# A change to a kernel

A Trainium2 kernel in raw Bass. Each change is traced through the code before it is run; then its result is given, and at the end why.

## The inputs

From the reference program:

~~~python
kernel_name = 'mk_adaln_ffn_d1_seqx_r4_66b874'
~~~

The reference program's inputs, by name, type and shape:

~~~text
x: float32 [4, 512, 512]
cond_2048: float32 [4, 512]
L0_cond_W_emb: float32 [512, 1024]
L0_cond_b_emb: float32 [1024]
L0_cond_g_norm: float32 [512]
L0_cond_W_qkv: float32 [512, 1536]
L0_cond_g_q: float32 [32]
L0_cond_g_k: float32 [32]
L0_cond_W_out: float32 [512, 512]
L0_ffn_ln1_w: float32 [512]
L0_ffn_ln2_w: float32 [512]
L0_ffn_kv_d_w: float32 [512, 128]
L0_ffn_q_d_w: float32 [512, 128]
L0_ffn_k_u_w: float32 [128, 256]
L0_ffn_v_u_w: float32 [128, 512]
L0_ffn_q_u_w: float32 [128, 256]
L0_ffn_rope_k_w: float32 [512, 256]
L0_ffn_rope_q_w: float32 [128, 256]
L0_ffn_o_w: float32 [512, 512]
L0_ffn_sh_gate: float32 [512, 256]
L0_ffn_sh_up: float32 [512, 256]
L0_ffn_sh_down: float32 [256, 512]
L0_ffn_r_gate: float32 [7, 512, 256]
L0_ffn_r_up: float32 [7, 512, 256]
L0_ffn_r_down: float32 [7, 256, 512]
L0_ffn_router_w: float32 [512, 7]
L0_ffn_router_b: float32 [7]
~~~

## The kernel

This version passes the check below. Parts that the changes do not touch are left out, as marked.

~~~python
from contextlib import ExitStack
import math
import numpy as np
import concourse.bass as bass
from concourse import mybir
F32 = mybir.dt.float32
F32R = mybir.dt.float32r
I32 = mybir.dt.int32
ALU = mybir.AluOpType
ACT = mybir.ActivationFunctionType
AX = mybir.AxisListType
P = 128
B, S, D = 4, 512, 512
NT, NC = S // P, D // P
H, DH = 16, 32
RD = DH // 2
# ... lines 17 to 20 left out
HPG, NG = P // DH, H * DH // P
SCALE = float(DH) ** -0.5
SCALING = 8.0
EPS_COND, EPS_FFN = 1e-6, 1e-5
NEG = -1e30
MAGIC = 0x5F3759DF
XSTACK = 3 * DH
NSTK = 8
VW = DH + 1
NPR = H // 2
HALF = P // 2
OW = HALF + VW
STEPS_P = 2 * NT
NB = 2 * B
STEPS_H = H * NT
NSTEPS = NB * STEPS_H
# ... lines 37 to 42 stand in the diff
def normalize(j):
# ... lines 44 to 55 stand in the diff
        for m, key in zip(steps, keys):
            at.setdefault(m, []).append(key)
    each = lambda kind, b, n: [(kind, b, x) for x in range(n)]
    turns = lambda b, g: [("turn", b, g, c) for c in "kq"]
    hscales = lambda b, g: [("hscale", b, g, c) for c in "kq"]
    if i >= 0:
        put((5,), [("back", i, NPR - 1)])
        put((8,), [("turn_o", i, NC - 1)])
        put((23, 27, 31, 35) if phase(j) == 1 else (25, 29, 33, 37), each("out", i, NT))
        if phase(i) == 2:
            put((26, 30, 34, 38), each("square2", i, NT))
            put((39, 40, 41, 42), each("norm2", i, 4))
            put((43, 44, 45, 46), each("scale2", i, NT))
# ... lines 69 to 78 stand in the diff
            put((m + 3, m + 5), turns(0, g))
    if j < NB and phase(j) == 1:
        for n, m in enumerate((17, 18, 20, 21, 23, 24, 26, 27) if k == 0 else (3, 5, 7, 11, 13, 15, 19, 21)):
            put((m, m + 2), [("qk", j, n), ("hsum", j, n)])
        put((30, 31, 32, 33) if k == 0 else (24, 25, 26, 27), each("hnorm", j, 4))
        put((26, 30, 33, 39) if k == B - 2 else (39, 47, 55, 59), each("v", j, NT))
        for g in range(NG):
            late = 3 if k == 0 and g == 0 else 0
            put((28, 29) if g == 0 and k else (33, 34) if g == 0 else (30 + 8 * g, 31 + 8 * g), hscales(j, g))
            put((32 + 8 * g + late, 34 + 8 * g + late), turns(j, g))
    elif j < NB:
        put((2, 5), [("kv_d", j), ("q_d", j)])
        for n in range(2 * NT):
            put((9 + 2 * n, 10 + 2 * n), [("qk", j, n), ("rope", j, n)])
        put((27, 31, 35, 39), each("v", j, NT))
        for g in range(NG):
            put((32 + 8 * g, 34 + 8 * g), turns(j, g))
    if after < NB:
        square, norm, scale = normalize(after)
        put((40, 41, 42, 43), square)
        put((44, 45, 46, 47), norm)
        put((51, 52, 53, 54), scale)
        put((60, 61, 62, 63), each("x", after, NC))
    put(range(13, 64, STEPS_P), each("back", k, NPR - 1))
    put((38, 46, 57), each("turn_o", k, NC - 1))
    if k == 0:
        put(range(40, 40 + NC), [("wo1", n) for n in range(NC)])
    if k == B - 2:
        put(range(57, 64), [("w2", n) for n in range(7)])
    if k == B:
        put(range(59, 63), [("wo2", n) for n in range(4)])
    if k == NB - 1:
        put((16,), [("upto", k)])
        put(range(50, 50 + NC + NI), [("ws", n) for n in range(NC + NI)])
# ... lines 113 to 118 left out
def head_step(M):
    k, m = divmod(M, STEPS_H)
    p, n = divmod(m, STEPS_P)
    return k, 2 * p + n % 2, n // 2
def max_turn(M):
    p, m = divmod(M + LEAD - STEPS_P - 1, STEPS_P)
    return p if m == 0 and 0 < p < NB * NPR else None
def loads_at(m):
    if m % STEPS_P:
        return ()
    q = m // STEPS_P + 3
    return (q // NPR, q % NPR),
def pair_done(M):
    m = M - (STEPS_P - 1) - LAG - 1
    return m // STEPS_P if m >= 0 and m % STEPS_P == 0 else None
IN_ORDER = list(FIRST) + [("max", 0)]
for M_ in range(NSTEPS):
    IN_ORDER += [("max", max_turn(M_))] if max_turn(M_) else []
    IN_ORDER += BESIDE[M_ // STEPS_H].get(M_ % STEPS_H, [])
IN_ORDER += AFTER
def numbered(kinds):
    return {key: n for n, key in enumerate(x for x in IN_ORDER if kinds(x))}
RING_NO = numbered(lambda x: x[0] in ("max", "x", "qk", "v", "turn", "kv_d", "q_d", "back", "turn_o", "out", "x2", "router", "upto"))
VALUE_NO = numbered(lambda x: x[0] in ("x", "turn") and x[1] < B and x[-1] != "k")
HI_NO = numbered(lambda x: x[0] in ("kv_d", "q_d", "turn_o", "x2") or x[0] in ("x", "turn") and x not in VALUE_NO)
NV = len(VALUE_NO)
# ... lines 145 to 157 left out
class Ring:
# ... lines 159 to 164 left out
    def bank(self, m):
        return self.banks[self.item(m) % self.n]
    def wait_free(self, eng, m):
        m = self.item(m)
        if m >= self.n:
            eng.wait_ge(self.free[m % self.n], m // self.n)
    def wait_full(self, eng, m):
        m = self.item(m)
        eng.wait_ge(self.full[m % self.n], m // self.n + 1)
    def wait_read(self, eng, m):
        m = self.item(m)
        eng.wait_ge(self.free[m % self.n], m // self.n + 1)
    def filled(self, ins, m):
        ins.then_inc(self.full[self.item(m) % self.n], 1)
    def cleared(self, ins, m):
        ins.then_inc(self.free[self.item(m) % self.n], 1)
def build(nc, x_d, cond_d, wemb_d, bemb_d, gnorm_d, wqkv_d, gq_d, gk_d, wout_d, ln1_d, ln2_d, kvd_d,
# ... lines 182 to 184 left out
    x1_s = dram("x1_s", (B, P, NT, D))
    acc_s = dram("acc_s", (B * S + SPARE, D))
    acc2_s = dram("acc2_s", (B * S + SPARE, D))
    x2_s = dram("x2_s", (B * S + SPARE, D))
    by_batch = lambda t: t[0:B * S].rearrange("(b t p) n -> b p t n", t=NT, p=P)
    split_s = dram("split_s", (NG, P, 4, S))
    with ExitStack() as ctx:
        sem = lambda name: ctx.enter_context(nc.semaphore(name))
        psum = ctx.enter_context(nc.psum_tensor("psum", [P, 8, 512], F32))
# ... lines 194 to 222 left out
        qk = heads_("qk", [P, NT, 2 * D])
        xt = heads_("xt", [P, NT, D])
        assert heads_.where == TILES_AT + TILES_SIZE
        tiles = Strip(TILES_AT)
        xg = tiles("tile_rows", [P, 2, D])
# ... lines 228 to 230 left out
        yb = tiles("tile_y", [P, 2, D])
        assert tiles.where == TILES_AT + TILES_SIZE
        first = Strip(WEIGHTS_AT)
        w1h, w1l = first("w1_hi", [P, NC, 3 * D], F32R), first("w1_lo", [P, NC, 3 * D], F32R)
        w1_raw = at("w1_raw", first.where - 4 * NC * 3 * D, [P, NC, 3 * D])
        o1h, o1l = first("wout_hi", [P, NC, D], F32R), first("wout_lo", [P, NC, D], F32R)
        o1_raw = at("wout_raw", first.where - 4 * NC * D, [P, NC, D])
# ... lines 238 to 242 left out
        o2h, o2l = second("wo_hi", [P, NC, D], F32R), second("wo_lo", [P, NC, D], F32R)
        o2_raw = at("wo_raw", second.where - 4 * NC * D, [P, NC, D])
        res = second("res", [P, NT, D])
        ln2row = second("ln2_row", [P, D])
        assert second.where <= first.where
        rest = Strip(first.where)
        split = rest("split", [P, 4, S], F32R)
# ... lines 250 to 252 left out
        stack = rest("stack", [P, 2, NSTK, S], F32R)
# ... lines 254 to 257 left out
        yt = rest("yt", [P, NT, D])
# ... lines 259 to 262 left out
        wemb = at("w_emb", rest.where - 4 * (NT * 2 * H + S + 2 * NC * S), [P, NC, 2 * D])
# ... lines 264 to 293 left out
        sum2, sum1 = final("second_sums", [P, B, NT, D]), final("first_sums", [P, B, NT, D])
# ... lines 295 to 301 left out
        w1_hi, w1_lo = sem("w1_hi_ready"), sem("w1_lo_ready")
# ... lines 303 to 308 left out
        v_ok, v_hi, v_lo = sem("value_ready"), sem("value_hi"), sem("value_lo")
        qk_ok = sem("qk_copied")
        hsq, hsum = sem("head_squares"), sem("head_square_sums")
        h_sc = sem("heads_scaled")
        rot_in, rot, rot_add = sem("rotary_inputs"), sem("rotary_terms"), sem("rotary_added")
        k_st, q_st = sem("split_k_stored"), sem("split_q_stored")
        stack_ld, rows_ld = [sem(f"stack_loaded{i}") for i in range(4)], [sem(f"max_rows_loaded{i}") for i in range(2)]
# ... lines 316 to 319 left out
        ring = Ring("ring", sem, (0, 1), RING_NO)
# ... lines 321 to 339 left out
        STEP_CONST, STEP_FIRST, STEP_COUNTED, STEP_PLACED, STEP_SLOTS, STEP_CHUNK = 11, 19, 29, 41, 47, 3
        HI_SLOT = ((0, 1, 0), (0, 1, 1), (0, 1, 2), (1, 3, 0), (2, 3, 1), (3, 3, 2), (4, 2, 0), (4, 2, 1), (5, 2, 2),
                   (5, 4, 0), (6, 4, 1), (6, 4, 2), (7, 5, 0), (7, 5, 1), (8, 5, 2), (8, 6, 0), (9, 6, 1), (9, 6, 2),
                   (13, 0, 0), (13, 0, 1), (13, 0, 2))
        POOL_SLOT = {(1, 2): 1, (3, 0): 2, (3, 1): 2, (3, 2): 3, (2, 0): 4, (2, 1): 5, (2, 2): 6, (4, 0): 7, (4, 1): 8,
                     (4, 2): 9, (5, 0): 10, (5, 1): 11, (5, 2): 12, (6, 0): 13, (6, 1): 14}
        TABLE_MID, TABLE_LATE = {8: (0,), 9: (2,), 10: (3,), 11: (5,), 12: (6, 7)}, {8: (1,), 10: (4,)}
        CHUNKS = 2 * B
        def step_chunk(n):
            return STEP_SLOTS + (n + 1) * STEP_CHUNK
        CONSTANTS, MEMORY = 8, 4
        def before(key, kind):
            return sum(x[0] == kind for x in IN_ORDER[:IN_ORDER.index(key)])
# ... lines 353 to 364 stand in the diff
                    for a in range(2):
                        wait_stack(sp, NPR * (j - 1) + 2 * g + a)
                sp.dma_start(split_s[g][:, 2:4], split[:, 2:4, :].bitcast(F32)).then_inc(k_st, 16)
            def store_q(j, g):
                if j < B:
                    sp.wait_ge(v_lo, VALUE_NO["turn", j, g, "q"] + 1)
                else:
                    ring.wait_read(sp, ("turn", j, g, "q"))
                sp.dma_start(split_s[g][:, 0:2], split[:, 0:2, :].bitcast(F32)).then_inc(q_st, 16)
            def load_pair(k, q):
                p = NPR * k + q
                if p >= 4:
                    sk.wait_full(sp, STEPS_P * (p - 4) + STEPS_P - 1)
                src = split_s[q // 2].rearrange("(h p) c t -> p c h t", p=DH)
                heads, at_ = slice(q % 2 * 2, q % 2 * 2 + 2), p % 4 * 2
                for n, (stored, parts) in enumerate(((k_st, (2, 2, 3)), (q_st, (0, 1, 0)))):
                    sp.wait_ge(stored, 16 * split_no(k, q // 2))
# ... lines 382 to 387 stand in the diff
                sp.dma_start(stack[XSTACK:XSTACK + 1, 0, at_:at_ + 2, :].bitcast(F32).rearrange("a h (t c) -> a (h t) c", c=P),
                             mrow[DH * (p % 2):DH * (p % 2) + 2 * NT, :].bitcast(F32)).then_inc(rows_ld[p % 2], 16)
            def load_x(j):
                if j:
                    ring.wait_full(sp, ("x", j - 1, NC - 1))
                if j < B:
                    src = x_d[j].rearrange("(t p) n -> p t n", p=P)
                else:
                    src = x1_s[j - B]
                    sp.wait_ge(y1_st, 16 * (j - B + 1))
                sp.dma_start(xt[:, :, :], src).then_inc(x_ld, 16)
            def store_x1(i):
                for t in (NT - 2, NT - 1):
# ... lines 401 to 420 left out
            for row, src in ((32, gq_d), (33, gk_d)):
                sp.dma_start(vrow[row:row + 1, :].rearrange("a (h d) -> a h d", d=DH),
                             src.rearrange("(a d) -> a d", a=1).unsqueeze(1).broadcast_to([1, HPG, DH])).then_inc(v_ld, 16)
            load_x(0)
            for n in range(2):
                sp.dma_start(wemb[:, 2 * n:2 * n + 2, :],
                             wemb_d.rearrange("(k p) n -> p k n", p=P)[:, 2 * n:2 * n + 2]).then_inc(wemb_ld, 16)
            for c in range(NC):
                sp.dma_start(w1_raw[:, c, :], wqkv_d[c * P:(c + 1) * P, :]).then_inc(w1_ld[c // 2], 16)
            sp.dma_start(rope[:, 0], cos_d.rearrange("(t p) r -> p t r", p=P)).then_inc(v2_ld, 16)
            sp.dma_start(rope[:, 1], sin_d.rearrange("(t p) r -> p t r", p=P)).then_inc(v2_ld, 16)
            sp.dma_start(rwt[:, :, 0:NR], rw_d.rearrange("(c p) e -> p c e", p=P)).then_inc(v2_ld, 16)
            sp.dma_start(rb[:, 0:NR], rb_d.rearrange("(a e) -> a e", a=1).broadcast_to([P, NR])).then_inc(v2_ld, 16)
            sp.dma_start(o1_raw[:, :, :], wout_d.rearrange("(c p) n -> p c n", p=P)).then_inc(o1_ld, 16)
# ... lines 435 to 446 stand in the diff
                for m in range(STEPS_H):
                    if max_turn(k * STEPS_H + m) is not None:
                        place_rows(max_turn(k * STEPS_H + m))
                    for key in BESIDE[k].get(m - 2, ()):
                        if key[0] == "turn":
                            {"k": store_k, "q": store_q}[key[3]](*key[1:3])
                    for next_, q in loads_at(m):
                        if k + next_ < NB and (k or m):
                            load_pair(k + next_, q)
                    if i >= B and m == 14:
                        load_residuals(i)
                    if m == (22 if k == 0 else 6) and k + 2 < NB:
                        load_x(k + 2)
# ... lines 460 to 474 left out
                    if k == B and m == 54:
                        ring.wait_full(sp, ("out", B - 1, NT - 1))
                        sp.dma_start(o2_raw[:, :, :], ow_d.rearrange("(c p) n -> p c n", p=P)).then_inc(o2_ld, 16)
                        sp.dma_start(ln2row[:, :], ln2_d.rearrange("(a n) -> a n", a=1).broadcast_to([P, D])).then_inc(o2_ld, 16)
# ... lines 479 to 524 left out
            last2 = max(r for r in range(NROUTED) if to_second(r))
            sp.wait_ge(y_added[1], 16 * (last2 // 2 + 1))
            sp.wait_ge(y_mm, NSHARED)
            for b in range(B - 1):
                sp.dma_start(sum2[:, b], by_batch(acc2_s)[b]).then_inc(sum2_ld, 16)
            sp.wait_ge(y_mm, NTILES)
            sp.dma_start(sum2[:, B - 1], by_batch(acc2_s)[B - 1]).then_inc(sum2_ld, 16)
            for q in range(2):
                sp.wait_ge(y_added[q], 16 * (NROUTED // 2))
            for b in range(B):
                sp.dma_start(sum1[:, b], by_batch(acc_s)[b]).then_inc(sum_ld[b], 16)
            for b in range(B):
                sp.wait_ge(summed, NT * (b + 1))
                sp.dma_start(out_d[b].rearrange("(t p) n -> p t n", p=P), sum1[:, b]).then_inc(out_st, 16)
# ... lines 539 to 547 stand in the diff
                return last
            def turn(key, src):
                ring.wait_free(pe, key)
# ... lines 551 to 560 stand in the diff
                return [(xh[:, c, t * P:(t + 1) * P], xl[:, c, t * P:(t + 1) * P]) for c in range(NC)]
            def o_tokens(t):
                return [(oh[:, c, t * P:(t + 1) * P], ol[:, c, t * P:(t + 1) * P]) for c in range(NC)]
            def w1(at_, n):
                return [(w1h[:, c, at_:at_ + n], w1l[:, c, at_:at_ + n]) for c in range(NC)]
            def w2(at_, n):
                return w2h[:, at_:at_ + n], w2l[:, at_:at_ + n]
            def w2d(at_, n):
                return [w2(W2_D + c * 512 + at_, n) for c in range(NC)]
            def latent(n, t):
                return kqh[:, n, t * P:(t + 1) * P], kql[:, n, t * P:(t + 1) * P]
            def beside(key):
                kind, j, *at_ = key
                if kind == "x":
                    c, = at_
                    if c == 0:
                        pe.wait_ge(x_n, NT * (j + 1))
                    turn(key, lambda t: xt[:, t, c * P:(c + 1) * P])
                elif kind == "kv_d":
                    for c in (NC - 2, NC - 1):
                        ring.wait_read(pe, ("x", j, c))
                    if j == B:
                        pe.wait_ge(w2_lo, len(W2_CUT))
                    product(key, w2d(0, P), chans())
                elif kind == "q_d":
                    product(key, w2d(P, P), chans())
# ... lines 587 to 597 stand in the diff
                                ring.wait_read(pe, (x, j))
                        product(key, [latent(1, t)], [w2(W2_Q, 512)])
                    else:
                        ring.wait_free(pe, key)
                        three(psum[:, ring.bank(key), 0:256], [latent(0, t)], [w2(W2_KU, 256)])
                        ring.filled(three(psum[:, ring.bank(key), 256:512], tokens(t), w2d(256, 256)), key)
                elif kind == "v":
                    t, = at_
                    if j < B:
                        product(key, tokens(t), w1(2 * D, D))
                    else:
                        product(key, [latent(0, t)], [w2(W2_VU, 512)])
                elif kind == "turn":
                    g, c = at_
                    if j < B:
                        pe.wait_ge(h_sc, 2 * NG * j + 2 * g + (1 if c == "k" else 2))
                    elif g == 0 and c == "k":
                        pe.wait_ge(rot_add, 2 * NT * (j - B + 1))
                    col = (D if c == "k" else 0) + g * P
                    turn(key, lambda t: qk[:, t, col:col + P])
                elif kind == "back":
# ... lines 619 to 621 left out
                    for t in range(NT):
                        last = nc.tensor.transpose(psum[:, ring.bank(key), t * P:t * P + OW],
                                                   ev[0:OW, p % 2, t * P:(t + 1) * P], ident[0:OW, 0:OW])
                    ring.filled(last, key)
                elif kind == "turn_o":
# ... lines 627 to 629 left out
                    turn(key, lambda t: oc[:, c % 2, t, :])
                elif kind == "out":
# ... lines 632 to 640 left out
                    product(key, o_tokens(t), [(wo[:, c, :], wl_[:, c, :]) for c in range(NC)])
                elif kind == "x2":
# ... lines 643 to 645 left out
                    turn(key, lambda t: res[:, t, c * P:(c + 1) * P])
                elif kind == "upto":
                    ring.wait_free(pe, key)
                    bank = ring.bank(key)
                    nc.tensor.matmul(psum[:, bank, 0:P], ones[:, :], below[:, :], start=True, stop=True)
                    ring.filled(nc.tensor.matmul(psum[:, bank, P:P + 1], below[:, :], ones[:, 0:1], start=True, stop=True), key)
                elif kind == "router":
                    if at_[0] == 0:
# ... lines 654 to 658 left out
                        last = three(psum[0:NE, ring.bank(key), :], [(rwh[:, c, :], rwl[:, c, :]) for c in range(NC)], chans())
                    else:
                        ring.wait_read(pe, ("router", j, 0))
                        ring.wait_free(pe, key)
                        for t in range(NT):
                            last = nc.tensor.transpose(psum[:, ring.bank(key), t * NE:(t + 1) * NE],
                                                       junk[0:NE, t * P:(t + 1) * P], ident[0:NE, 0:NE])
                    ring.filled(last, key)
            def scores(M):
                k, h, t = head_step(M)
                if M % STEPS_P == 0:
                    wait_stack(pe, M // STEPS_P)
# ... lines 671 to 673 left out
                bank = sq.bank(M)
                st = stack[0:XSTACK, :, h % NSTK]
                last = nc.tensor.matmul(psum[:, bank, 0:n], st[:, 0, t * P:(t + 1) * P], st[:, 1, 0:n],
                                        start=True, stop=not causal)
                if causal:
                    last = nc.tensor.matmul(psum[:, bank, t * P:n], mask[:, :], identr[:, :], start=False, stop=True)
                sq.filled(last, M)
            def turn_max(p):
                key = ("max", p)
                ring.wait_free(pe, key)
                for m in (STEPS_P - 2, STEPS_P - 1):
                    sq.wait_read(pe, STEPS_P * p + m)
                ring.filled(nc.tensor.transpose(psum[0:2 * NT, ring.bank(key), 0:P], nmax[:, p % 2, :], ident[:, :]), key)
            def scores_t(M):
                k, h, t = head_step(M)
                if M % STEPS_P == 0:
                    p = M // STEPS_P
# ... lines 691 to 694 left out
                bank = sk.bank(M)
                st = stack[0:XSTACK + 1, :, h % NSTK]
                last = nc.tensor.matmul(psum[:, bank, lo:S], st[:, 1, t * P:(t + 1) * P], st[:, 0, lo:S],
                                        start=True, stop=not causal)
                if causal:
                    last = nc.tensor.matmul(psum[:, bank, lo:lo + P], identr[:, :], mask[:, :], start=False, stop=True)
                sk.filled(last, M)
            def pv(M):
                k, h, t = head_step(M)
                p, side = M // STEPS_P, h % 2 * HALF
                if M % STEPS_P == 0:
# ... lines 706 to 711 left out
                nc.tensor.matmul(psum[side:side + VW, o.bank(p), lo:S], vals[k % 2][:, t, h, :], probs[:, M % NX, lo:S],
                                 start=(t == 0), stop=(t == NT - 1)).then_inc(pv_mm, 1)
            pe.wait_ge(c_ok, CONSTANTS)
            pe.wait_ge(v_ld, 6 * 16)
            nc.tensor.transpose(psum[:, 2, 0:34], vrow[0:34, :], ident[0:34, 0:34]).then_inc(vT, 1)
            pe.wait_ge(step, 1)
            pe.wait_ge(wemb_ld, 32)
            for m in range(2 * NC):
                for c in range(NC):
                    last = nc.tensor.matmul(psum[:, 3, m * B:(m + 1) * B], wemb[:, c, m * P:(m + 1) * P],
                                            vcol[:, c:16:4], start=(c == 0), stop=(c == NC - 1))
            last.then_inc(mod_mm, 1)
            for key in FIRST:
                if key in RING_NO:
                    beside(key)
            pe.wait_ge(r_ok, 2)
# ... lines 728 to 734 stand in the diff
                if M < NSTEPS:
                    if max_turn(M) is not None:
                        turn_max(max_turn(M))
                    scores_t(M)
                if (M - LAG) % GROUP == GROUP - 1 and M > LAG:
                    for n in range(GROUP):
                        pv(M - LAG - GROUP + 1 + n)
                if M < NSTEPS:
                    for key in BESIDE[M // STEPS_H].get(M % STEPS_H, ()):
                        if key in RING_NO:
                            beside(key)
            def tile_turn(i):
                if i in ROUTED:
# ... lines 748 to 834 left out
            for s in range(NTILES):
# ... lines 836 to 845 left out
                for n in TABLE_MID.get(s, ()):
# ... lines 847 to 851 left out
                for n in TABLE_LATE.get(s, ()):
# ... lines 853 to 860 left out
        def _(act):
            def copy(out, src):
                return nc.scalar.activation(out, src, ACT.Copy)
            def bank_of(key):
                ring.wait_full(act, key)
                return psum[:, ring.bank(key), :]
            def hi_of(key, out):
                copy(out, bank_of(key)).then_inc(hi_ok, 1)
            def hi_of_value(key, out):
                n = VALUE_NO[key]
                act.wait_ge(v_ok, n + 1)
                copy(out, vs[:, n % 2, :]).then_inc(v_hi, 1)
            def beside(key):
                kind, j, *at_ = key
                if kind == "square":
# ... lines 876 to 883 left out
                elif kind == "square2":
# ... lines 885 to 889 left out
                    act.wait_ge(x_sq, before(key, "square"))
# ... lines 891 to 906 left out
                elif kind == "qk":
                    n, = at_
                    t, c = divmod(n, 2)
                    if j < B:
                        ring.cleared(copy(qk[:, t, c * D:(c + 1) * D], bank_of(key)), key)
                    else:
                        bank = bank_of(key)
                        copy(qk[:, t, c * D:(c + 1) * D].rearrange("p (h d) -> p h d", d=DH)[:, :, 0:RD],
                             bank[:, 0:H * RD].rearrange("p (h d) -> p h d", d=RD)).then_inc(qk_ok, 1)
                        n += 2 * NT * (j - B)
                        if n >= 2:
                            act.wait_ge(rot, n - 1)
                        ring.cleared(copy(rp[:, c, :], bank[:, H * RD:]), key)
                elif kind == "v":
                    t, = at_
                    if j >= 2:
                        act.wait_ge(pv_mm, STEPS_H * (j - 1))
# ... lines 924 to 931 stand in the diff
                        hi_of(key, split[:, {"q": 0, "k": 2}[c], :])
                elif kind == "turn_o":
                    c, = at_
                    if j == 0 and c == 0:
                        act.wait_ge(spare_set, 3 * 16)
                    if j and c == 0:
                        ring.wait_full(act, ("out", j - 1, NT - 1))
                    hi_of(key, oh[:, c, :])
            def max_rows(p):
                key = ("max", p)
                ring.cleared(copy(mrow[DH * (p % 2):DH * (p % 2) + 2 * NT, :], bank_of(key)[0:2 * NT, 0:P]), key)
            def pair_out(p):
                act.wait_ge(pv_mm, STEPS_P * (p + 1))
                if p >= 2:
                    ring.wait_full(act, ("back", *divmod(p - 2, NPR)))
                o.cleared(copy(ev[0:OW, p % 2, :], psum[0:OW, o.bank(p), :]), p)
# ... lines 948 to 961 left out
                    copy(o2h[:, n, :], o2_raw[:, n, :]).then_inc(o2_hi, 1)
                else:
                    act.wait_ge(es_ld, 48)
                    copy(esh[:, n, :], es_raw[:, n, :]).then_inc(es_hi, 1)
            act.wait_ge(vT, 1)
            for t in range(NT):
                beside(FIRST[t])
            act.wait_ge(c_ok, CONSTANTS)
            copy(identr[:, :], ident[:, :]).then_inc(r_ok, 1)
            copy(mask[:, :], vs[:, 0, 0:P]).then_inc(r_ok, 1)
            act.wait_ge(m_ok, MEMORY)
            for c in range(NC):
                act.wait_ge(w1_ld[c // 2], 32)
# ... lines 975 to 981 stand in the diff
            for M in range(NSTEPS):
                k, m = divmod(M, STEPS_H)
                sk.wait_full(act, M)
                if M >= NX:
                    act.wait_ge(pv_mm, M - NX + 1)
                lo = head_step(M)[2] * P if phase(k) == 2 else 0
                sk.cleared(nc.scalar.activation(probs[:, M % NX, lo:S], psum[:, sk.bank(M), lo:S], ACT.Exp, scale=SCALE), M)
                if pair_done(M) is not None:
                    pair_out(pair_done(M))
                if max_turn(M) is not None:
                    max_rows(max_turn(M))
                for key in BESIDE[k].get(m, ()):
                    if key[0] in ("wo1", "w2", "wo2", "ws"):
# ... lines 995 to 1025 left out
            def shared_out(i):
# ... lines 1027 to 1030 left out
                nc.scalar.activation(yb[:, q, :], psum[:, YB, :], ACT.Copy, scale=1.0 / SCALING).then_inc(y_out, 1)
# ... lines 1032 to 1037 left out
            for s in range(NTILES):
# ... lines 1039 to 1054 left out
                if s == CHOOSE_SLOT - 1:
                    act.wait_ge(lg_ok, B)
                    nc.scalar.activation(tied[:, :, :], logits[:, :, :], ACT.Exp, scale=-1.0).then_inc(g_exp, 1)
# ... lines 1058 to 1060 left out
        def _(pool):
# ... lines 1062 to 1074 left out
            def lo_of_value(key, hi, out):
                n = VALUE_NO[key]
                pool.wait_ge(v_hi, n + 1)
                nc.gpsimd.tensor_tensor(out, vs[:, n % 2, :], hi.bitcast(F32), ALU.subtract).then_inc(v_lo, 1)
            def beside(key):
# ... lines 1080 to 1083 left out
                elif kind == "turn" and j < B and at_[1] == "q":
                    lo_of_value(key, split[:, 0, :], split[:, 1, :])
                elif kind == "qk" and j < B:
# ... lines 1087 to 1090 left out
                    if n >= 2:
                        pool.wait_ge(hsum, n - 1)
                    if at_[0] == 0:
                        pool.wait_ge(v_lo, sum(x in VALUE_NO for x in IN_ORDER[:IN_ORDER.index(key)]))
                    src = qk[:, t, c * D:(c + 1) * D]
                    nc.gpsimd.tensor_tensor(vs[:, n % 2, :], src, src, ALU.mult).then_inc(hsq, 1)
                elif kind == "rope":
# ... lines 1098 to 1102 left out
                    nc.gpsimd.tensor_tensor(
                        qk[:, t, c * D:(c + 1) * D].rearrange("p (h d) -> p h d", d=DH)[:, :, RD:DH],
# ... lines 1105 to 1111 left out
            def weights(key):
                kind, n = key
                if kind == "wo1":
                    pool.wait_ge(o1_hi, n + 1)
                    nc.gpsimd.tensor_tensor(o1l[:, n, :], o1_raw[:, n, :], o1h[:, n, :].bitcast(F32),
                                            ALU.subtract).then_inc(o1_lo, 1)
                elif kind == "w2":
                    at_, width = W2_CUT[n]
                    pool.wait_ge(w2_hi, n + 1)
                    nc.gpsimd.tensor_tensor(w2l[:, at_:at_ + width], w2_raw[:, at_:at_ + width],
                                            w2h[:, at_:at_ + width].bitcast(F32), ALU.subtract).then_inc(w2_lo, 1)
                elif kind == "wo2":
                    pool.wait_ge(o2_hi, n + 1)
                    nc.gpsimd.tensor_tensor(o2l[:, n, :], o2_raw[:, n, :], o2h[:, n, :].bitcast(F32),
                                            ALU.subtract).then_inc(o2_lo, 1)
                else:
# ... lines 1128 to 1137 stand in the diff
            for n in range(NC):
                d = o1_raw[:, n, n * P:(n + 1) * P]
                nc.gpsimd.tensor_tensor(d, d, ident[:, :], ALU.add).then_inc(o1_id, 1)
            for k in range(NB):
                for m in range(STEPS_H):
                    for key in BESIDE[k].get(m, ()):
                        if key[0] in ("wo1", "w2", "wo2", "ws"):
                            weights(key)
                        else:
                            beside(key)
            for t in range(NT):
                beside(("out", LAST, t))
            def split_expert(e, c):
                pool.wait_ge(er_hi, 3 * EXPERT_ORDER.index(e) + c + 1)
                nc.gpsimd.tensor_tensor(erl[:, e, 2 * c:2 * c + 2, :], ew_raw[e][:, 2 * c:2 * c + 2, :],
                                        erh[:, e, 2 * c:2 * c + 2, :].bitcast(F32), ALU.subtract).then_inc(er_lo, 1)
# ... lines 1154 to 1192 left out
        def _(dve):
# ... lines 1194 to 1216 left out
            def lo_of(key, hi, out):
                dve.wait_ge(hi_ok, HI_NO[key] + 1)
                ring.cleared(V.tensor_tensor(out, psum[:, ring.bank(key), :], hi.bitcast(F32), ALU.subtract), key)
            def value(key, s1, s2):
                n = VALUE_NO[key]
                ring.wait_full(dve, key)
                if n >= 2:
                    dve.wait_ge(v_lo, n - 1)
                src = psum[:, ring.bank(key), :]
# ... lines 1226 to 1231 left out
            def beside(key):
                kind, j, *at_ = key
                if kind == "norm":
# ... lines 1235 to 1237 left out
                    rsqrt_part(k, sst[:, :], rst[:, 0, :], rst[:, 1, :], 1.0 / D, EPS_COND if j < B else EPS_FFN)
                elif kind == "scale":
# ... lines 1240 to 1253 left out
                elif kind == "hsum":
# ... lines 1255 to 1258 left out
                    V.tensor_reduce(ssh[:, t, c * H:(c + 1) * H], vs[:, n % 2, :].rearrange("p (h d) -> p h d", d=DH),
                                    AX.X, ALU.add).then_inc(hsum, 1)
                elif kind == "hnorm":
                    k, = at_
                    if k == 0:
                        dve.wait_ge(hsum, 2 * NT * (j + 1))
                    rsqrt_part(k, ssh[:, :, :].rearrange("p t h -> p (t h)"), rsh[:, 0, :], rsh[:, 1, :], 1.0 / DH, EPS_COND)
                elif kind == "hscale":
                    g, c = at_
                    col = (D if c == "k" else 0) + g * P
                    x = qk[:, :, col:col + P].rearrange("p t (h d) -> p t h d", d=DH)
                    r = rsh[:, 0, :].rearrange("p (t x) -> p t x", t=NT)[:, :, col // DH:col // DH + HPG]
                    V.tensor_tensor(x, x, r.unsqueeze(3).broadcast_to([P, NT, HPG, DH]), ALU.mult).then_inc(h_sc, 1)
                elif kind == "rope":
                    n, = at_
                    t, c = divmod(n, 2)
                    ring.wait_read(dve, ("qk", j, n))
# ... lines 1276 to 1278 left out
                    else:
                        dve.wait_ge(v_lo, NV)
# ... lines 1281 to 1288 left out
                elif kind == "turn":
# ... lines 1290 to 1292 left out
                    else:
                        n = {"q": 0, "k": 2}[c]
                        lo_of(key, split[:, n, :], split[:, n + 1, :])
# ... lines 1296 to 1298 left out
                elif kind == "back":
                    p, = at_
                    ring.wait_full(dve, key)
                    src = psum[:, ring.bank(key), :].rearrange("p (t a d) -> p t a d", a=2, d=HALF)
                    r = rden[:, p % 2]
                    link(V.reciprocal(r, src[:, :, :, DH]))
                    to = oc[:, p // 2 % 2, :, p % 2 * 2 * DH:(p % 2 + 1) * 2 * DH].rearrange("p t (a d) -> p t a d", d=DH)
                    ring.cleared(V.tensor_tensor(to, src[:, :, :, 0:DH], r.unsqueeze(3).broadcast_to([P, NT, 2, DH]),
                                                 ALU.mult), key)
                elif kind == "out":
                    t, = at_
                    ring.wait_full(dve, key)
                    if j < B:
                        if t == 0:
                            dve.wait_ge(y1_st, 16 * j)
                        ring.cleared(V.tensor_copy(yt[:, t, :], psum[:, ring.bank(key), :]), key)
                    else:
                        if t == 0:
                            dve.wait_ge(r_ld, 32 * (j - B + 1))
                        ring.cleared(V.tensor_tensor(res[:, t, :], psum[:, ring.bank(key), :], res[:, t, :], ALU.add), key)
                elif kind == "norm2":
# ... lines 1320 to 1322 left out
                    rsqrt_part(k, sst2[:, :], rst2[:, 0, :], rst2[:, 1, :], 1.0 / D, EPS_FFN)
# ... lines 1324 to 1331 left out
                elif kind == "upto":
                    ring.wait_full(dve, key)
                    bank = ring.bank(key)
                    glink(V.tensor_copy(upto[:, :], psum[:, bank, 0:P]))
                    glink(V.tensor_scalar(tok1[:, :], upto[:, 0:B * NT], float(P), 1.0, ALU.mult, ALU.add))
                    glink(V.tensor_scalar(spare1[:, :], psum[:, bank, P:P + 1], float(B * S + 1), None, ALU.add))
                    glink(V.tensor_tensor(tok1[:, :], tok1[:, :], psum[:, bank, P:P + 1].broadcast_to([P, B * NT]), ALU.add))
# ... lines 1339 to 1346 left out
                elif kind == "router":
                    ring.wait_full(dve, key)
                    if at_[0] == 0:
                        ring.cleared(V.tensor_copy(junk[0:NE, :], psum[0:NE, ring.bank(key), :]), key)
                    else:
                        V.tensor_tensor(logits[:, (j - B) * NT:(j - B + 1) * NT, :],
                                        psum[:, ring.bank(key), 0:NT * NE].rearrange("p (t e) -> p t e", e=NE),
# ... lines 1354 to 1356 left out
            def maximum(M):
                k, h, t = head_step(M)
                sq.wait_full(dve, M)
                n = (t + 1) * P if phase(k) == 2 else S
                c = h % 2 * NT + t
                sq.cleared(V.tensor_reduce(nmax[:, M // STEPS_P % 2, c:c + 1], psum[:, sq.bank(M), 0:n], AX.X, ALU.max,
                                           negate=True), M)
            for n in range(2):
                V.memset(vals[n][:, :, :, :], 1.0).then_inc(m_ok, 1)
            V.memset(stack[XSTACK:XSTACK + 1, 1, :, :].bitcast(F32), 1.0).then_inc(m_ok, 1)
            V.memset(psum[DH:HALF, o.banks[0], :], 0.0).then_inc(m_ok, 1)
            dve.wait_ge(vT, 1)
            link(V.tensor_copy(vcol[:, 0:34], psum[:, 2, 0:34]))
            link(V.tensor_tensor(gqk[:, :], vcol[:, 32:33], vcol[:, 33:34], ALU.mult))
            link(V.memset(rwt[:, :, NR:NE], 0.0))
# ... lines 1372 to 1392 stand in the diff
                maximum(M)
            for M in range(NSTEPS):
                if M + LEAD < NSTEPS:
                    maximum(M + LEAD)
                if M < NSTEPS:
                    k, m = divmod(M, STEPS_H)
                    for key in BESIDE[k].get(m, ()):
                        if key[0] == "w2":
                            n = key[1]
                            if n < NC:
                                dve.wait_ge(w2_ld, 7 * 16)
                                w = w2_raw[:, n * 512:(n + 1) * 512]
                                V.tensor_scalar(w, w, vcol[:, 28 + n:29 + n], None, ALU.mult).then_inc(w2_sc, 1)
                        elif key[0] not in ("wo1", "wo2", "ws"):
                            beside(key)
            def lo_of_x(i):
                dve.wait_ge(x_hi, i + 1)
                V.tensor_tensor(xtl[:, i % 2].rearrange("p c t -> p (c t)"), psum[:, XB[i % 2], :],
                                xth[:, i % 2].rearrange("p c t -> p (c t)").bitcast(F32), ALU.subtract).then_inc(x_lo, 1)
# ... lines 1412 to 1417 left out
            def lo_of_h(i):
                q = i % 2
                dve.wait_ge(h_hi, i + 1)
                V.tensor_tensor(htl[:, q].rearrange("p n t -> p (n t)"), psum[:, HB, q * INNER:(q + 1) * INNER],
                                hth[:, q].rearrange("p n t -> p (n t)").bitcast(F32), ALU.subtract).then_inc(h_lo, 1)
# ... lines 1423 to 1455 left out
            def weigh_and_place():
# ... lines 1457 to 1462 left out
                glink(V.tensor_tensor(payload[:, :, :, 2], wtop[:, :, :], payload[:, :, :, 1], ALU.subtract))
# ... lines 1464 to 1516 left out
            def split_expert(e, c):
                dve.wait_ge(er_hi, 3 * EXPERT_ORDER.index(e) + c + 1)
                V.tensor_tensor(erl[:, e, 2 * c:2 * c + 2, :], ew_raw[e][:, 2 * c:2 * c + 2, :],
                                erh[:, e, 2 * c:2 * c + 2, :].bitcast(F32), ALU.subtract).then_inc(er_lo2, 1)
# ... lines 1521 to 1607 left out
def kernel(**inputs):
# ... lines 1609 to 1622 left out
    args.append(nc.dram_tensor("out_dram", (B, S, D), F32, kind="ExternalOutput").ap())
# ... lines 1624 to 1626 left out
~~~

## The check

Each version is built for the chip and then run in the instruction-level simulator with its race detector on. The run must end, and the outputs must be finite and agree with the reference within bounds. A version can fail by a data race, a semaphore race, a deadlock, NaN or inf, wrong values, a read of memory that it has not written, or a refusal by the build. The simulator fills memory that was never written with NaN and refuses most reads of bytes that still belong to an earlier tile.

## Change 1, to the kernel above

~~~diff
--- before.py
+++ after.py
@@ -37,6 +37,7 @@
 LEAD = 14
 LAG = 2
 GROUP = 4
+DIRECT = 2
 NX = 2 * GROUP
 def phase(k):
     return 1 if k < B else 2
@@ -44,12 +45,13 @@
     return ([("square", j, t) for t in range(NT)], [("norm", j, n) for n in range(4)], [("scale", j, t) for t in range(NT)])
 def before_heads(j):
     keys = [key for part in normalize(j) for key in part] + [("x", j, c) for c in range(NC)]
+    square, norm, scale = normalize(j + 1)
     for n in range(2 * NT):
         keys += [("qk", j, n)] + ([("hsum", j, n - 1)] if n else [])
-    keys += [("hsum", j, 2 * NT - 1)] + [("v", j, t) for t in range(NT)] + [("hnorm", j, n) for n in range(4)]
-    for g in range(2):
-        keys += [("hscale", j, g, c) for c in "kq"] + [("turn", j, g, c) for c in "kq"]
-    return keys
+        keys += {2: square, 5: norm, 6: scale}.get(n, [])
+    keys += [("hsum", j, 2 * NT - 1)] + [("hnorm", j, n) for n in range(4)] + [("hscale", j, 0, c) for c in "kq"]
+    keys += [("v", j, t) for t in range(NT - 1)] + [("turn", j, 0, c) for c in "qk"] + [("v", j, NT - 1)]
+    return keys + [("hscale", j, 1, c) for c in "kq"] + [("turn", j, 1, c) for c in "qk"]
 def beside_heads(k):
     i, j, after, at = k - 1, k + 1, k + 2, {}
     def put(steps, keys):
@@ -69,10 +71,6 @@
             put((47, 49, 51, 53), each("x2", i, NC))
             put((55, 59), each("router", i, 2))
     if k == 0:
-        square, norm, scale = normalize(j)
-        put((4, 5, 6, 7), square)
-        put((8, 8, 9, 9), norm)
-        put((10, 10, 11, 11), scale)
         put((12, 13, 15, 16), each("x", j, NC))
         for g, m in ((2, 1), (3, 9)):
             put((m, m + 1), hscales(0, g))
@@ -353,12 +351,12 @@
         W2_D, W2_KU, W2_Q, W2_VU = 0, 2048, 2304, 2816
         W2_CUT = [(n * 512, 512) for n in range(6)] + [(3072, 256)]
         def wait_stack(eng, p):
-            eng.wait_ge(stack_ld[p % 4], 96 * (p // 4 + 1))
+            eng.wait_ge(stack_ld[p % 4], 96 * (p // 4 + 1) + 96)
         block = ctx.enter_context(nc.Block())
         @block.sync
         def _(sp):
             def split_no(j, g):
-                return NG * j + g + 1
+                return NG * j + g + 1 - DIRECT
             def store_k(j, g):
                 ring.wait_read(sp, ("turn", j, g, "k"))
                 if j:
@@ -382,6 +380,18 @@
                     for role, c in enumerate(parts):
                         sp.dma_start(stack[DH * role:DH * role + DH, 1 - n, at_:at_ + 2, :].bitcast(F32),
                                      src[:, c, heads, :]).then_inc(stack_ld[p % 4], 16)
+            def load_direct(p):
+                g = p // 2
+                for n, parts in ((1, (0, 1, 0)), (0, (2, 2, 3))):
+                    if n:
+                        sp.wait_ge(v_lo, VALUE_NO["turn", 0, g, "q"] + 1)
+                    else:
+                        ring.wait_read(sp, ("turn", 0, g, "k"))
+                    for role, c in enumerate(parts):
+                        for h in range(2):
+                            at_ = (2 * p + h) % HPG * DH
+                            sp.dma_start(stack[DH * role:DH * role + DH, 1 - n, 2 * p + h, :].bitcast(F32),
+                                         split[at_:at_ + DH, c, :].bitcast(F32)).then_inc(stack_ld[p], 16)
             def place_rows(p):
                 ring.wait_read(sp, ("max", p))
                 at_ = p % 4 * 2
@@ -435,12 +445,9 @@
             sp.wait_ge(c_ok, CONSTANTS)
             for t_ in (acc_s, acc2_s, x2_s):
                 sp.dma_start(t_[B * S:, :], oh[:, 0, :].bitcast(F32)).then_inc(spare_set, 16)
-            for g in range(2):
-                store_k(0, g)
-                store_q(0, g)
-                for a in range(2):
-                    load_pair(0, 2 * g + a)
             load_x(1)
+            for p in range(2 * DIRECT):
+                load_direct(p)
             place_rows(0)
             for k in range(NB):
                 i, j = k - 1, k + 1
@@ -539,9 +546,11 @@
             sp.wait_ge(out_st, 16 * B)
         @block.tensor
         def _(pe):
-            def three(out, lhs, rhs):
+            def three(out, lhs, rhs, ready=None):
                 n = len(lhs)
                 for i, ((ah, al), (bh, bl)) in enumerate(zip(lhs, rhs)):
+                    if ready:
+                        ready(i)
                     nc.tensor.matmul(out, ah, bh, start=(i == 0), stop=False)
                     nc.tensor.matmul(out, al, bh, start=False, stop=False)
                     last = nc.tensor.matmul(out, ah, bl, start=False, stop=(i == n - 1))
@@ -551,10 +560,13 @@
                 for t in range(NT):
                     last = nc.tensor.transpose(psum[:, ring.bank(key), t * P:(t + 1) * P], src(t), ident[:, :])
                 ring.filled(last, key)
-            def product(key, lhs, rhs):
+            def product(key, lhs, rhs, ready=None):
                 ring.wait_free(pe, key)
                 n = rhs[0][0].shape[-1]
-                ring.filled(three(psum[:, ring.bank(key), 0:n], lhs, rhs), key)
+                ring.filled(three(psum[:, ring.bank(key), 0:n], lhs, rhs, ready), key)
+            def first_chunk_ready(c):
+                pe.wait_ge(v_lo, VALUE_NO["x", 0, c] + 1)
+                pe.wait_ge(w1_lo, c + 1)
             def chans():
                 return [(xh[:, c, :], xl[:, c, :]) for c in range(NC)]
             def tokens(t):
@@ -587,11 +599,9 @@
                 elif kind == "qk":
                     t, c = divmod(at_[0], 2)
                     if j < B:
-                        if at_[0] == 0:
+                        if at_[0] == 0 and j:
                             pe.wait_ge(v_lo, VALUE_NO["x", j, NC - 1] + 1)
-                            if j == 0:
-                                pe.wait_ge(w1_lo, NC)
-                        product(key, tokens(t), w1(c * D, D))
+                        product(key, tokens(t), w1(c * D, D), None if at_[0] or j else first_chunk_ready)
                     elif c == 0:
                         if t == 0:
                             for x in ("kv_d", "q_d"):
@@ -728,7 +738,8 @@
             pe.wait_ge(m_ok, MEMORY)
             for M in range(LEAD):
                 scores(M)
-            turn_max(0)
+                if M == STEPS_P + 1:
+                    turn_max(0)
             for M in range(NSTEPS + LAG):
                 if M + LEAD < NSTEPS:
                     scores(M + LEAD)
@@ -924,8 +935,11 @@
                     ring.cleared(copy(vals[j % 2][:, t, :, 0:DH], bank_of(key).rearrange("p (h d) -> p h d", d=DH)), key)
                 elif kind == "turn":
                     g, c = at_
-                    if NG * j + g:
-                        act.wait_ge({"k": k_st, "q": q_st}[c], 16 * (NG * j + g))
+                    if 0 < NG * j + g <= DIRECT:
+                        for p in (2 * g - 2, 2 * g - 1):
+                            wait_stack(act, p)
+                    elif NG * j + g:
+                        act.wait_ge({"k": k_st, "q": q_st}[c], 16 * (NG * j + g - DIRECT))
                     if c == "q" and j < B:
                         hi_of_value(key, split[:, 0, :])
                     else:
@@ -975,7 +989,7 @@
                 copy(w1h[:, c, :], w1_raw[:, c, :]).then_inc(w1_hi, 1)
             for key in FIRST[NT:]:
                 beside(key)
-                if key == ("x", 0, NC - 1):
+                if key == ("v", 0, 0):
                     act.wait_ge(rw_ok, 1)
                     copy(rwh[:, :, :], rwt[:, :, :]).then_inc(rw_hi, 1)
             max_rows(0)
@@ -1128,10 +1142,6 @@
                     pool.wait_ge(es_hi, n + 1)
                     nc.gpsimd.tensor_tensor(esl[:, n, :], es_raw[:, n, :], esh[:, n, :].bitcast(F32),
                                             ALU.subtract).then_inc(es_lo, 1)
-            for c in (1, 3):
-                pool.wait_ge(w1_hi, c + 1)
-                nc.gpsimd.tensor_tensor(w1l[:, c, :], w1_raw[:, c, :], w1h[:, c, :].bitcast(F32),
-                                        ALU.subtract).then_inc(w1_lo, 1)
             for key in FIRST:
                 beside(key)
             pool.wait_ge(o1_ld, 16)
@@ -1372,21 +1382,22 @@
             link(V.memset(rb[:, NR:NE], 0.0))
             for key in FIRST[NT:3 * NT]:
                 beside(key)
+            for c in range(NC):
+                dve.wait_ge(w1_hi, c + 1)
+                V.tensor_tensor(w1l[:, c, :], w1_raw[:, c, :], w1h[:, c, :].bitcast(F32), ALU.subtract).then_inc(w1_lo, 1)
             dve.wait_ge(mod_mm, 1)
             link(V.tensor_tensor(modall[:, :, :], psum[:, 3, 0:2 * NC * B].rearrange("p (m b) -> p b m", b=B),
                                  vcol[:, 16:16 + 2 * NC].unsqueeze(1).broadcast_to([P, B, 2 * NC]), ALU.add))
             link(V.scalar_tensor_tensor(out=modall[:, :, 0:NC], in0=modall[:, :, 0:NC], scalar=1.0,
                                         in1=vcol[:, 24:24 + NC].unsqueeze(1).broadcast_to([P, B, NC]),
                                         op0=ALU.add, op1=ALU.mult))
-            for c in (0, 2):
-                dve.wait_ge(w1_hi, c + 1)
-                V.tensor_tensor(w1l[:, c, :], w1_raw[:, c, :], w1h[:, c, :].bitcast(F32), ALU.subtract).then_inc(w1_lo, 1)
             dve.wait_ge(r_ok, 2)
             for key in FIRST[3 * NT:]:
                 beside(key)
-                if key == ("x", 0, NC - 1):
+                if key == ("hnorm", 0, 3):
                     dve.wait_ge(v2_ld, 64)
                     dve.sem_inc(rw_ok, 1)
+                if key == ("turn", 0, 0, "k"):
                     dve.wait_ge(rw_hi, 1)
                     V.tensor_tensor(rwl[:, :, :], rwt[:, :, :], rwh[:, :, :].bitcast(F32), ALU.subtract).then_inc(rw_lo, 1)
             for M in range(LEAD):
~~~

### Trace

1. The hunks in order:
- DIRECT = 2 is added.
- `before_heads` interleaves square/norm/scale of batch 1 into the qk keys, moves hnorm and hscale before v, and turns q before k.
- `beside_heads(0)` loses square/norm/scale of batch 1.
- `wait_stack` gains +96, and `split_no` loses DIRECT.
- `load_direct` copies `split` rows to `stack` without `split_s`.
- The SP prologue becomes load_x(1), four load_direct, place_rows(0).
- `three`/`product` take a `ready` hook, and qk(0,0) waits chunk by chunk on v_lo and w1_lo.
- turn_max(0) moves inside the LEAD loop at M == 9.
- ACT's turn waits change, and the rwh copy moves to v(0,0).
- Pool's two w1l subtractions are removed and DVE does all four. The rw_ok and rwl points move.

2. Counts on stack_ld. `load_direct` issues 2 parts × 3 roles × 2 h = 12 DMAs, so 192. `wait_stack` for p = 0..3 asks 96·1+96 = 192. For p = 4, `load_pair` adds 6·16 = 96, giving 288 = 96·2+96. For the last pair, p = 63, the wait is 96·16+96 = 1632, and sixteen uses of stack_ld[3] give 192+15·96 = 1632. Every wait asks for the full total. Could load_pair(4) fill p = 0's count early? It first waits `sk.wait_full(sp, 7)`, which PE reaches only after wait_stack(0).

3. Store counts. The prologue no longer stores groups 0 and 1 of batch 0. The first store is (0,2), with split_no = 2+1-2 = 1. Pair 4 loads at m = 8: `loads_at(8)` gives q = 4, group 2, waiting 16. turns(0,2) sit at m = 4 and 6, so the stores are issued at SP m = 6 and 8, and the m = 8 store precedes the load in the loop body. Group (1,0) has split_no 3, after (0,2), (0,3), (1,0). The numbers agree. Does any load still read split_s for pairs 0..3 of k = 0? `if k + next_ < NB and (k or m)` skips m = 0, so none does.

4. `load_direct` contents. For n = 1 the parts (0,1,0) go to stack[...,0,...]. `load_pair` has q at n = 1, also index 0. k parts (2,2,3) go to index 1 in both. Rows: p = 1, h = 1 gives 3·32 = 96..127 and slot 3. p = 2, h = 0 gives row 0 and slot 4, equal to p % 4 * 2. Both sides are [32, 512] F32 with partitions in dim 0. DMA may touch SBUF on both sides.

5. Is `split` complete when read? q: v_lo at VALUE_NO+1 means Pool wrote split[:,1] after v_hi, so ACT's split[:,0] is done too. k: `ring.wait_read` means DVE's lo_of finished, and that waited on hi_ok. The source is ready.

6. Is `split` overwritten too early? ACT for turn(0,1,q) and turn(0,1,k) waits on stacks 0 and 1 at 192, which includes both the q and k copies. turn(0,2) waits on 2 and 3. turn(0,3) has 3 > DIRECT and waits 16·1, the store of (0,2). turn(1,0) waits 16·2. Pool's and DVE's lo writes follow ACT's hi write. Closed by `for p in (2 * g - 2, 2 * g - 1): wait_stack(act, p)`.

7. Cycle check on SP: load_direct(0),(1) need turns (0,0). Then ACT can enter (0,1), and load_direct(2),(3) need turns (0,1). place_rows(0) needs max 0 read, which follows scores. The chain goes one way.

8. load_x(1) earlier. It waits `ring.wait_full(sp, ("x", 0, 3))`, so the transposes of batch 0 have finished reading xt, and scale(0) lies before them. ACT's square(1) after qk(0,2) needs this load; SP reaches it after c_ok only, with no dependence on later keys. Had it stayed after the pair loads there would be a cycle, but it was moved. norm(1) follows qk5 and scale(1) follows qk6, by which point squares are issued on ACT. PE's x(0,0) wait of x_n ≥ 4 cannot be met by batch 1, since batch 1 loads after x(0,3) is full. The square and scale bodies are left out. Their old place in k = 0, and steps 40..54 of other batches, overlap turn values in `vs`, so a dump into `vs` is not indicated.

9. Reordering of FIRST. RING_NO, VALUE_NO and HI_NO all come from IN_ORDER, and PE, ACT, Pool and DVE walk FIRST in that order. FIRST[:4] is still square(0), FIRST[4:12] norm and scale of 0. h_sc: hscale k,q give 1 and 2; turn q waits 2, then turn k waits 1. For g = 1 it is 4, then 3. hnorm waits hsum ≥ 8 and all eight hsum keys precede it. `vs` at turn(0,0,q): n = 4 waits v_lo ≥ 3; the preceding hsum reads waited for Pool's writes, and DVE's own wait for hsum ≥ 8 in hnorm, ahead of this turn, covers those reads.

10. v(0,3) now sits between turns. It reads xh and xl, which are next rewritten by x(1), whose hi copy follows v_ok, hence PE transposes issued after v(0,3). TensorE matmuls complete in program order, as the Trainium skill's TensorE page says.

11. w1l. w1_raw starts at `first.where - 4 * NC * 3 * D`, exactly on w1l, so the subtraction is in place. DVE waits w1_hi c+1 for each c in turn; w1_lo rises 1..4 in chunk order. With a single producer, `w1_lo, c + 1` means chunk c. The same holds for v_lo with Pool as producer. ACT's w1h copies need m_ok = 4, incremented by DVE's memsets before these waits, so no cycle. Does removing Pool's wait on w1_hi expose anything? Pool's first x work waits v_hi, later on ACT than those copies.

12. qk(0,0) pauses within a group. The bank is ring-owned after wait_free; start is only at i = 0 and no other matmul enters PE meanwhile. Ring clears for x(0,2), x(0,3) come from DVE's value work and do not need qk. Later qk keys inherit all four chunk waits.

13. rw: ACT after v(0,0) waits rw_ok. DVE increments after hnorm(0,3), which needs only qk and hsum, ahead of v. v2_ld comes from SP DMAs with no later dependency. DVE then waits rw_hi after turn(0,0,k); ACT has passed v(0,0) by then. No loop.

14. turn_max(0) at M = 9: maxima 6 and 7 need only scores 6 and 7, already issued, and DVE runs them after FIRST. The ring order stays: all FIRST, then max 0. nmax[:,0] is rewritten at M = 16, whose score is issued on PE behind the transpose, and `sq.wait_full` orders it. nmax[:,1] columns written meanwhile are other bytes.

15. Weighing: no fault follows from the printed lines. The riskiest new access is the direct read of `split` while later turns rewrite it, closed by ACT's wait_stack on both pairs at 192. The remaining doubt lies in the hidden square/norm/scale bodies now running among the qk keys. The forecast is a pass.

Verdict before the run: it passes the check (chance of passing: 85 in 100).

### Result

The version passed the check.

## Why change 1 passed

A near version deadlocked:

~~~text
DeadlockException: Deadlock detected!
simulate(): machine quiescent with 31 timeline(s) still parked — deadlock:
  core 0 I-12256: parked on SemWait { wait: SyncWait { sync_type: semaphore, id: 109, ant_name: Some("router_weights_scaled"), wait_mode: sem_ge_imm, wait_value: Some(1), wait_reg: None }, receive_overhead_ns: 8 }
  core 0 I-1489: parked on SemWait { wait: SyncWait { sync_type: semaphore, id: 162, ant_name: Some("ring_free1"), wait_mode: sem_ge_imm, wait_value: Some(7), wait_reg: None }, receive_overhead_ns: 29 }
[cut]
~~~

From that version to this one:

~~~diff
--- before.py
+++ after.py
@@ -1395,7 +1395,8 @@
             for key in FIRST[3 * NT:]:
                 beside(key)
-                if key == ("turn", 0, 0, "k"):
+                if key == ("hnorm", 0, 3):
                     dve.wait_ge(v2_ld, 64)
                     dve.sem_inc(rw_ok, 1)
+                if key == ("turn", 0, 0, "k"):
                     dve.wait_ge(rw_hi, 1)
                     V.tensor_tensor(rwl[:, :, :], rwt[:, :, :], rwh[:, :, :].bitcast(F32), ALU.subtract).then_inc(rw_lo, 1)
~~~

The move most likely to break is the reordering of `FIRST` together with the `rw_ok` handshake. ACT stops after v(0,0) at `act.wait_ge(rw_ok, 1)`, before it drains v(0,1). In this version DVE raises `rw_ok` after hnorm(0,3), which stands before every v key, so DVE needs nothing that ACT does past that wait.

In the near version `dve.sem_inc(rw_ok, 1)` came after `("turn", 0, 0, "k")`. That turn's `lo_of` waits on ACT's `hi_ok`, which ACT can give only past `rw_ok`.

The message fits. "router_weights_scaled" at value 1 is likely ACT's `rw_ok` wait; the naming line is left out. "ring_free1" at 7 fits PE at turn(0,0,q). Ring items are x 0..3, qk 4..11, v(0,0..2) 12..14 and turn q 15, so `wait_free` asks `free[1]` for 15//2 = 7. The seventh clear is item 13, v(0,1), an ACT copy behind the parked wait. DVE stops before the increment, at turn(0,0,q), where `ring.wait_full` in `value` waits for PE. That closes the cycle ACT, PE, DVE.

The deciding rule comes from the code: an increment must not stand, on its own engine, behind work that needs the waiter's later instructions. The message fits it, and the repair, which moves only the `v2_ld` wait and the `rw_ok` increment, bears it out.

On a chip. No chip run of this version is shown, and a pass in the simulator leaves that open.

The trace in hindsight. Step 13 decided it, placing the increment "ahead of v" and the `rw_hi` wait after ACT has passed v(0,0).

Step 13's "which needs only qk and hsum" is false: DVE walks norm(1) and scale(1) first (`{2: square, 5: norm, 6: scale}`), so it also needs ACT's squares and `load_x(1)`. These precede v, so no cycle.

Step 8's "SP reaches it after c_ok only" holds for reaching the call in the printed lines; `load_x(1)` itself then waits for ("x", 0, 3) to be full, as the same step says.

Step 1's "moves hnorm and hscale before v" is true of hscale for group 0 only: `("hscale", j, 1, c)` stands after the last v key.

Step 8 rested on left-out square, norm and scale bodies, step 9 on the unprinted definition of `FIRST`, and step 12 on a partly printed `value`. The simulator pass settles the doubt about those bodies for this run only.

To carry over. When keys are reordered around a two-way handshake between in-order engines, list what the signalling engine runs before its increment and check that none of it needs the waiter's work after its wait, including ring slots the waiter frees for a third engine.
